# A change to a kernel

A Trainium2 kernel in raw Bass. Each change is traced through the code before it is run; then its result is given, and at the end why.

## The inputs

The reference program's inputs, by name, type and shape:

~~~text
x: float32 [2, 48, 48, 512]
L0_conv_W_qkv: float32 [512, 1536]
L0_conv_b_qkv: float32 [1536]
L0_conv_rpb: float32 [8, 13, 13]
L0_conv_W_proj: float32 [512, 512]
L0_conv_b_proj: float32 [512]
L1_conv_Wq: float32 [512, 512]
L1_conv_Wk: float32 [512, 512]
L1_conv_Wv: float32 [512, 512]
L1_conv_Wo: float32 [512, 512]
L1_conv_rel_pos_bias: float32 [95, 8]
L1_conv_particle_rel_pos_bias: float32 [31, 8]
~~~

## The kernel

This version passes the check below. Parts that the changes do not touch are left out, as marked.

~~~python
from contextlib import ExitStack
import numpy as np
import concourse.bass as bass
from concourse import mybir
F32 = mybir.dt.float32
F32R = mybir.dt.float32r
ALU = mybir.AluOpType
ACT = mybir.ActivationFunctionType
AX = mybir.AxisListType
B = 2
HW = 48
T = HW * HW
C = 512
P = 128
KC = C // P
NT = T // P
CH = 384
NCH = T // CH
EPS = 1e-5
BIG = 1e30
D0 = 32
H0 = P // D0
G0 = 2
SCALE0 = float(D0) ** -0.5
KS = 7
QR, QW = 8, 16
BR, BW = 4, 22
BAND = BR * BW
NB = HW // BR
CW = HW // QW
# ... lines 31 to 33 left out
PADR, PADC = 23, 43
OFFR, OFFC = 5, 15
TTW = 16 * 28
RUN = 15 * PADC + 28
# ... lines 38 to 43 left out
NU = HW + 3
KGW = NU * HW
NG = 2 * G0 + G1
CREDIT = 8
RING = 4
def chunks_of(keys):
# ... lines 50 to 60 stand in the diff
        _who = "a" if len(EVC) % 5 in (0, 2) else "d"
        EVC[_n, _c] = (_who, len(EVC) % 2)
        EVC_TOTAL[_who] += 1
def na_tiles():
    out = []
    for cw in range(CW):
# ... lines 67 to 79 left out
NTAB = len(NA_TABLES)
V_RING = T // (KC * BAND)
TAB_RING = 3
def build(nc, a):
    ctx = ExitStack()
    with ctx:
        def sb(name, shape, dt=F32):
            return ctx.enter_context(nc.sbuf_tensor(name, shape, dt))
        def sem(name):
            return ctx.enter_context(nc.semaphore(name))
        def overlay(*choices):
            made, largest = [], max(choices, key=lambda c: sum(int(np.prod(s[1][1:])) for s in c))
            for c in choices:
                if c is not largest:
                    with ExitStack() as scope:
                        made += [scope.enter_context(nc.sbuf_tensor(n, s, d)) for n, s, d in c]
            made += [sb(n, s, d) for n, s, d in largest]
            return {t.name: t for t in made}
        def dram(name, shape):
            return nc.dram_tensor(name, shape, F32).ap()
        res_d = dram("res_d", (P, KC, T))
        rpb_d = dram("rpb_d", (8, PADR, PADC))
# ... lines 102 to 116 stand in the diff
                     ("tab", [P, TAB_RING, 16, BW], F32)])
        KG0, TT, tmpt, tab = o["KG0"], o["TT"], o["tmpt"], o["tab"]
        KG = [KG0, KG1]
        Wg = sb("Wg", [P, KC, 3 * P])
        Wo = sb("Wo", [P, KC, C])
        Pb = sb("Pb", [P, T])
        PT = sb("PT", [P, 2, 512])
        ident = sb("ident", [P, P])
# ... lines 125 to 130 left out
        bqkv = sb("bqkv", [P, 2 * G0, 3])
# ... lines 132 to 134 left out
        mv = sb("mv", [P, KC, 2])
        gm = sb("gm", [P, KC])
        dv = sb("dv", [P, KC])
        sd = sb("sd", [P, KC])
        rstd = sb("rstd", [P, KC])
        cmax = sb("cmax", [P, 8])
# ... lines 141 to 151 stand in the diff
        s_const = sem("s_const")
        s_dram = sem("s_dram")
        s_set = sem("s_set")
        s_setp = sem("s_setp")
# ... lines 156 to 162 left out
        s_vd = sem("s_vd")
        s_bs = sem("s_bs")
        s_gp = sem("s_gp")
# ... lines 166 to 171 stand in the diff
        s_lo = sem("s_lo")
        s_vw = sem("s_vw")
        s_pv = sem("s_pv")
        s_pe = sem("s_pe")
        s_stk = [sem(f"s_stk{i}") for i in range(2)]
# ... lines 177 to 182 left out
        n_ex = sem("n_ex")
        n_tp = sem("n_tp")
        n_ev = sem("n_ev")
# ... lines 186 to 197 stand in the diff
                         "tp",
                         "eva",
                         "evd",
                         "pv",
                         "dn",
# ... lines 203 to 216 left out
        def hold(eng, semaphore, value):
            eng.wait_ge(semaphore, value)
            eng.sem_inc(s_held, 1)
# ... lines 220 to 256 left out
        def group_index(kind, b, g):
            return b * NG + g + {"na": 0, "self": G0, "causal": 2 * G0}[kind]
        def v_banks(kind):
# ... lines 260 to 265 stand in the diff
        def v_base(kind, b, g):
# ... lines 267 to 273 stand in the diff
                "na": g * (H0 // 2 * STK_NA),
                "self": g * (H0 // 2 * STK_SELF) + G0 * H0 // 2 * STK_NA,
                "causal": g * (H1 // 2 * STK_C) + G0 * H0 // 2 * (STK_NA + STK_SELF)}[kind]
        @block.sync
        def _(sp):
            def setup():
                consts = [(ident, a["ident"]), (avg, a["avg"]), (rowm, a["rowm"]), (colm, a["colm"]),
                          (bqkv, a["bqkv"]), (bproj, a["bproj"])]
                for dst, src in consts:
                    sp.dma_start(dst.ap(), src).then_inc(s_const, 16)
                sp.dma_start(YT[:, 0, 0:3 * P], a["qoh"]).then_inc(s_const, 16)
                sp.dma_start(YT[:, 1, 0:P], a["rev"]).then_inc(s_const, 16)
                sp.dma_start(YT[:, 2, 0:NU], a["tmask"]).then_inc(s_const, 16)
                n = a["relp"].shape[1]
                sp.dma_start(YT[0:8, 14, 0:n], a["relp"]).then_inc(s_const, 16)
# ... lines 289 to 330 left out
            def stack(j, slot, with_q):
                r = slice(D0 * j, D0 * j + D0)
                for i, src in enumerate((KH, KL, KH, KL)):
                    sp.dma_start(KST[D0 * i:D0 * i + D0, slot, :].bitcast(F32), src[r, :].bitcast(F32))\
                        .then_inc(s_stk[slot], 16)
                if with_q:
                    for i, src in enumerate((QH, QH, QL, QL)):
                        sp.dma_start(QS[D0 * i:D0 * i + D0, slot, :].bitcast(F32), src[r, :].bitcast(F32))\
                            .then_inc(s_stk[slot], 16)
# ... lines 340 to 342 left out
            def na(b, g):
                n0 = b * (G0 * H0 * NT) + g * (H0 * NT)
                h0 = b * (G0 * H0) + g * H0
                for j in range(H0):
                    if j >= 2:
                        hold(sp, n_sc, n0 + NT * (j - 1))
                        hold(sp, n_tab, (h0 + (j - 1)) * NTAB)
                    stack(j, j % 2, True)
                    sp.dma_start(TT[:, j % 2], tt_d[bass.ds(g * H0 + j, 1)].rearrange(
                        "o p (r c) -> p (o r) c", c=28)).then_inc(n_tt[j % 2], 16)
                stacks_end("na", b, g, H0 // 2 * STK_NA)
# ... lines 354 to 383 stand in the diff
                    for i, src in enumerate((KH, KL)):
                        sp.dma_start(KST[D1 * i:D1 * i + D1, j, :].bitcast(F32), src[r, :].bitcast(F32))\
                            .then_inc(s_stk[j], 16)
                    for i in range(2):
                        sp.dma_start(QS[D1 * i:D1 * i + D1, j, :].bitcast(F32), QH[r, :].bitcast(F32))\
                            .then_inc(s_stk[j], 16)
                stacks_end("causal", b, g, H1 // 2 * STK_C)
            def outp(b, layer):
                n0 = b * (2 * NCH * KC) + layer * NCH * KC
# ... lines 393 to 410 left out
        def _(pe):
            def mm(*args, **kw):
                return nc.tensor.matmul(*args, skip_group_check=True, **kw)
# ... lines 414 to 472 left out
            def na(b, g):
                n0 = b * (G0 * H0 * NT) + g * (H0 * NT)
                with pe.Fori(0, H0 // 2) as hp:
                    m0 = n0 + hp * (2 * NT)
                    total = 2 * NT
                    def scores(n, base=0):
                        slot, (t, cw, cls, lo, nb) = (n // NT) % 2, NA_TILES[n % NT]
                        if n % NT == 0:
                            pe.wait_ge(s_stk[slot], stk_base("na", b, g) + hp * STK_NA + STK_NA)
                        pe.wait_ge(n_ad, m0 + (CREDIT + n - RING + 1))
                        keys = KST[:, slot, :].rearrange("p (r c) -> p r c", c=HW)[
                            :, lo * BR:(lo + nb) * BR, COL0[cw]:COL0[cw] + BW]
                        bank = SC[:, (n % RING) * 512:(n % RING) * 512 + nb * BAND]
                        mm(bank, QS[:, slot, t * P:(t + 1) * P], keys, start=True, stop=True)\
                            .then_inc(n_sc, 1)
                    def pv(n):
                        t, cw, cls, lo, nb = NA_TILES[n % NT]
                        pe.wait_ge(n_ev, m0 + (n + 1))
                        pe.wait_ge(n_nr, m0 + (CREDIT + n - 1))
                        for k in range(nb):
                            last = mm(OV_NA[n % 2], PT[0:BAND, n % 2, k * P:(k + 1) * P],
                                      Vb[0:BAND, cw * NB + lo + k, :],
                                      start=(k == 0), stop=(k == nb - 1))
                        last.then_inc(n_pv, 1)
                    for n in range(2):
                        scores(n)
                    for n in range(total):
# ... lines 500 to 503 left out
                        for k in range(nb):
                            last = nc.tensor.transpose(TP[0:BAND, n % 2, k * P:(k + 1) * P],
                                                       Pb[:, (n % 4) * 512 + k * BAND:(n % 4) * 512 + (k + 1) * BAND],
                                                       ident[:, :])
                        last.then_inc(n_tp, 1)
                        if n >= 1:
                            pv(n - 1)
                    pv(total - 1)
            def transposes(chunk, slot, s, at):
                k0, w = chunk
                for k in range(0, w, P):
                    r = min(P, w - k)
# ... lines 516 to 571 stand in the diff
                tiles = [(j, i) for j in range(H1) for i in range(NT)]
                sc0 = gi * (H1 * L1_PER_HEAD)
                t0 = gi * (H1 * NT)
                ex = 0
                ev = {"a": 0, "d": 0}
                def scores(n, c):
                    j, i = tiles[n]
                    o, w = L1_CHUNKS[i][c]
                    if i == 0 and c == 0:
                        pe.wait_ge(s_stk[j], stk_base("causal", b, g) + STK_C)
                        pe.wait_ge(c_kg, gi * H1 + (j + 1))
                    r = slice(D1 * j, D1 * j + D1)
                    q = slice(i * P, (i + 1) * P)
                    bank = SC[:, o:o + w]
                    u = (HW - 1 - i * P // HW) * HW + o
                    mm(bank, QS[:, j, q], KST[:, j, o:o + w], start=True, stop=False)
                    mm(bank, QL[r, q], KH[r, o:o + w], start=False, stop=False)
                    mm(bank, qoh[:, i % 3, :], KG[j][:, u:u + w], start=False, stop=True)\
                        .then_inc(s["sc"], 1)
                def pv(n, c):
                    j, i = tiles[n]
                    if c == 0 :
                        pe.wait_ge(s["nr"], t0 + (n + CREDIT))
                    who, slot = EVC[n, c]
                    ev[who] += 1
                    pe.wait_ge(s["ev" + who], gi * EVC_TOTAL[who] + ev[who])
                    o, w = L1_CHUNKS[i][c]
                    for k in range(0, w, P):
                        rows = min(P, w - k)
                        end = o + k + rows == causal_keys(i)
                        last = mm(OV[:, 0:P], PT[0:rows, slot, k:k + P], V[0:rows, (o + k) // P, :], start=(o + k == 0), stop=end)
                    if end:
                        last.then_inc(s["pv"], 1)
# ... lines 605 to 607 left out
                for n, (j, i) in enumerate(tiles):
                    here = len(L1_CHUNKS[i])
                    ahead = len(L1_CHUNKS[tiles[n + 1][1]]) if n + 1 < len(tiles) else 0
                    for c in range(max(here, ahead)):
                        if c < here:
                            ex += 1
                            pe.wait_ge(s["ex"], sc0 + ex)
# ... lines 615 to 621 left out
                pv(*behind)
            def outp(b, layer):
                n0 = b * (2 * NCH) + layer * NCH
                pe.wait_ge(s_wo, b * 32 + 16 * (layer + 1))
                for c in range(NCH):
                    for t in range(3):
# ... lines 628 to 636 stand in the diff
                products(b, layer, NCH - 1)
            def products(b, layer, c):
                n0 = b * (2 * NCH) + layer * NCH
                pe.wait_ge(s_oy, n0 * 3 + 3 * (c + 1))
                for m in range(KC):
                    n = c * KC + m
                    if n >= 4:
                        pe.wait_ge(s_oa, n0 * KC + (CREDIT + n - 3))
                    for k in range(KC):
                        last = mm(SC[:, (n % 4) * 512:(n % 4) * 512 + CH], Wo[:, k, m * P:(m + 1) * P],
                                  yT[:, c % 2, k, :], start=(k == 0), stop=(k == KC - 1))
                    last.then_inc(s_om, 1)
            def final(b):
                for t in range(NT):
                    if t >= 2:
                        pe.wait_ge(s_fe, b * NT + (t - 1))
                    for k in range(KC):
                        last = nc.tensor.transpose(TP[:, t % 2, k * P:(k + 1) * P],
                                                   XN[:, k, t * P:(t + 1) * P], ident[:, :])
                    last.then_inc(s_ft, 1)
            run_phases(pe, setup, load, norm, proj, na, selfa, causal, outp, final)
        @block.scalar
        def _(act):
            def setup():
                act.sem_inc(s_xe, CREDIT)
# ... lines 662 to 667 stand in the diff
            def load(b):
                for t in range(0, NT, 2):
                    act.wait_ge(s_xt, b * NT + (t + 1))
                    if t:
                        act.wait_ge(s_xe, b * NT + (CREDIT + t))
                    nc.scalar.activation(XN[:, :, t * P:(t + 1) * P],
                                         TP[:, t % 2, :].rearrange("p (k n) -> p k n", k=KC),
                                         ACT.Copy).then_inc(s_xe, 1)
            def norm(b, layer):
                d0 = b * 2 + layer
                act.wait_ge(s_st, d0 * 6 + 5)
                nc.scalar.activation(sd[:, :], dv[:, :], ACT.Sqrt, bias=epst[:, 0:1]).then_inc(s_sq, 1)
            def proj(kind, b, g):
                gi = group_index(kind, b, g)
                for n in range(2 * NCH):
                    c, m = n // 2, 1 - n % 2
                    act.wait_ge(s_pq, gi * (2 * NCH) + (n + 1))
                    src = SC[:, (n % 3) * 512:(n % 3) * 512 + CH]
                    dst = (QH, KH)[m][:, c * CH:(c + 1) * CH]
# ... lines 687 to 690 left out
                    bias = bsel[:, m:m + 1]
                    if n == 0:
                        nc.scalar.activation(bsel[:, :], bqkv[:, bass.ds(g + row, 1), :].rearrange(
                            "p o n -> p (o n)"), ACT.Copy).then_inc(s_bs, 1)
                        act.wait_ge(s_bs, (b * (2 * G0) + g + (row + 1)))
                    if kind == "na" and m == 0:
                        dst = dst.rearrange("p (w r c) -> p w r c", w=CW, c=QW)
                        src = src.rearrange("p (r w c) -> p w r c", w=CW, c=QW)
                    nc.scalar.activation(dst, src, ACT.Identity, bias=bias).then_inc(s_hi, 1)
                v0 = v_base(kind, b, g)
                for n, (t0, w) in enumerate(v_banks(kind)):
                    if n % 2:
                        continue
# ... lines 704 to 713 stand in the diff
                    m0 = n0 + hp * (2 * NT)
                    def copy(n):
                        nb = NA_TILES[n % NT][4]
                        act.wait_ge(n_tp, m0 + (n + 1))
                        nc.scalar.activation(PT[0:BAND, n % 2, 0:nb * P], TP[0:BAND, n % 2, 0:nb * P],
                                             ACT.Copy).then_inc(n_ev, 1)
                    for n in range(2 * NT):
                        w = NA_TILES[n % NT][4] * BAND
                        act.wait_ge(n_nm, m0 + (n + 1))
                        p = Pb[:, (n % 4) * 512:(n % 4) * 512 + w]
                        nc.scalar.activation(p, p, ACT.Exp, bias=nmax[:, n % RING:n % RING + 1],
                                             accum_out=rsum[:, n % RING, 0:1]).then_inc(n_ex, 1)
                        if n:
# ... lines 727 to 752 stand in the diff
                tp0 = gi * (H1 * L1_PER_HEAD)
                t0 = gi * (H1 * NT)
                tp = 0
                pending = None
                def copy(n, c, count):
                    who, slot = EVC[n, c]
                    if who == "a":
                        w = -(-L1_CHUNKS[n % NT][c][1] // P) * P
                        act.wait_ge(s["tp"], tp0 + count)
                        nc.scalar.activation(PT[:, slot, 0:w], TP[:, slot, 0:w], ACT.Copy)\
                            .then_inc(s["eva"], 1)
                for n in range(H1 * NT):
                    i = n % NT
                    act.wait_ge(s["nm"], t0 + (n + 1))
                    act.wait_ge(s["dn"], t0 + (n + CREDIT - 1))
                    for c, (o, w) in enumerate(L1_CHUNKS[i]):
                        nc.scalar.activation(Pb[:, o:o + w], SC[:, o:o + w], ACT.Exp,
                                             bias=nmax[:, n % 2:n % 2 + 1],
                                             accum_out=rsum[:, n % 2, c:c + 1]).then_inc(s["ex"], 1)
# ... lines 772 to 775 left out
            def outp(b, layer):
                n0 = b * (2 * NCH) + layer * NCH
                for c in range(NCH):
                    for t in range(3):
                        n = 3 * c + t
                        act.wait_ge(s_op, n0 * 3 + (n + 1))
                        if t == 0 and c >= 2:
                            act.wait_ge(s_om, n0 * KC + KC * (c - 1))
# ... lines 784 to 796 stand in the diff
            def final(b):
                for t in range(0, NT, 2):
                    act.wait_ge(s_ft, b * NT + (t + 1))
                    if t:
                        act.wait_ge(s_fe, b * NT + t)
                    nc.scalar.activation(YT[:, t, :], TP[:, t % 2, :], ACT.Copy).then_inc(s_fe, 1)
            run_phases(act, setup, load, norm, proj, na, selfa, causal, outp, final)
        @block.vector
        def _(dve):
# ... lines 806 to 870 left out
            def proj(kind, b, g):
                gi = group_index(kind, b, g)
                for n in range(2 * NCH):
# ... lines 874 to 878 left out
                    if kind == "na" and m == 0:
                        src = src.rearrange("p (r w c) -> p w r c", w=CW, c=QW)
                        hi = hi.rearrange("p (w r c) -> p w r c", w=CW, c=QW)
                        lo = lo.rearrange("p (w r c) -> p w r c", w=CW, c=QW)
                    if kind == "causal":
                        ins = nc.vector.tensor_tensor(lo, src, hi.bitcast(F32), ALU.subtract)
                    else:
                        parts = [(lo, src, hi)] if kind != "na" or m else [
                            (lo[:, w], src[:, w], hi[:, w]) for w in range(CW)]
                        for lo_, src_, hi_ in parts:
                            ins = nc.vector.scalar_tensor_tensor(
                                out=lo_, in0=src_, scalar=bsel[:, m:m + 1], in1=hi_.bitcast(F32),
                                op0=ALU.add, op1=ALU.subtract)
                    ins.then_inc(s_lo, 1)
                v0 = v_base(kind, b, g)
                for n, (t0, w) in enumerate(v_banks(kind)):
                    if n % 2 == 0:
# ... lines 896 to 905 stand in the diff
                    m0 = n0 + hp * (2 * NT)
                    k0 = (b * (G0 * H0) + g * H0 + hp * 2) * NTAB
                    def norm_out(n):
                        e, t = n % RING, NA_TILES[n % NT][0]
                        dve.wait_ge(n_pv, m0 + (n + 1))
# ... lines 911 to 917 stand in the diff
                        tb = (n // NT) * NTAB + NA_TABLE_OF[n % NT]
                        if n >= 3:
                            norm_out(n - 3)
                        dve.wait_ge(n_sc, m0 + (n + 1))
                        hold(dve, n_tab, k0 + (tb + 1))
                        w = nb * BAND
                        nc.vector.tensor_tensor_reduce(
# ... lines 925 to 927 left out
                            op0=ALU.add, op1=ALU.max, accum_out=cmax[:, n % 2:n % 2 + 1]).then_inc(n_ad, 1)
                        dve.wait_ge(n_ad, m0 + (CREDIT + n + 1))
                        nc.vector.tensor_scalar(nmax[:, n % RING:n % RING + 1], cmax[:, n % 2:n % 2 + 1], -1.0, None,
                                                ALU.mult).then_inc(n_nm, 1)
                    for n in range(2 * NT - 3, 2 * NT):
                        norm_out(n)
            def negate_max(s, e, chunks, count):
                dve.wait_ge(s["cm"], count)
                nc.vector.tensor_reduce(nmax[:, e:e + 1], cmax[:, 0:chunks], AX.X, ALU.max, negate=True)\
                    .then_inc(s["nm"], 1)
            def finish(s, e, chunks, count, exps, mine, out):
                dve.wait_ge(s["ex"], exps)
                nc.vector.tensor_reduce(den[:, e:e + 1], rsum[:, e, 0:chunks], AX.X, ALU.add)\
                    .then_inc(s["dn"], 1)
                dve.wait_ge(s["dn"], count + CREDIT)
                nc.vector.reciprocal(rden[:, e:e + 1], den[:, e:e + 1]).then_inc(s["rd"], 1)
                dve.wait_ge(s["rd"], count)
                dve.wait_ge(s["pv"], count)
# ... lines 946 to 991 stand in the diff
                sc0 = gi * (H1 * L1_PER_HEAD)
                t0 = gi * (H1 * NT)
                for j in range(H1):
                    ps = PS[:, bass.ds(g * H1 + j, 1), :].to_broadcast([P, NU, HW])
                    ts = TS[:, bass.ds(g * H1 + j, 1), :].rearrange("p o u -> p u o").to_broadcast([P, NU, HW])
                    nc.vector.tensor_tensor(KG[j].ap().rearrange("p (u n) -> p u n", n=HW), ps, ts, ALU.add)\
                        .then_inc(c_kg, 1)
                sc = [0]
                def chunk_max(n, c):
                    o, w = L1_CHUNKS[n % NT][c]
                    sc[0] += 1
                    dve.wait_ge(s["sc"], sc0 + sc[0])
                    nc.vector.tensor_reduce(cmax[:, c:c + 1], SC[:, o:o + w], AX.X, ALU.max)\
                        .then_inc(s["cm"], 1)
                def out_of(n):
                    i, j = n % NT, n // NT
                    exps = j * L1_PER_HEAD + sum(len(L1_CHUNKS[x]) for x in range(i + 1))
                    finish(s, n % 2, len(L1_CHUNKS[i]), t0 + (n + 1), sc0 + exps, slice(j * D1, (j + 1) * D1),
                           YT[:, i, bass.ds(g * P + j * D1, D1)])
# ... lines 1011 to 1023 left out
                                nc.vector.tensor_copy(PT[:, slot, 0:w], TP[:, slot, 0:w]).then_inc(s["evd"], 1)
# ... lines 1025 to 1031 left out
            def outp(b, layer):
                n0 = b * (2 * NCH * KC) + layer * NCH * KC
                for c in range(NCH):
                    for m in range(KC):
# ... lines 1036 to 1038 left out
                        dst = XN[:, m, :].rearrange("p (c r) -> p r c", r=HW)[:, c * QR:(c + 1) * QR, :]
                        src = SC[:, (n % 4) * 512:(n % 4) * 512 + CH].rearrange("p (r c) -> p r c", c=HW)
# ... lines 1041 to 1044 left out
                        else:
                            nc.vector.tensor_tensor(dst, src, add, ALU.add).then_inc(s_oa, 1)
            def final(b):
                for t in range(1, NT, 2):
                    dve.wait_ge(s_ft, b * NT + (t + 1))
                    dve.wait_ge(s_fe, b * NT + t)
                    nc.vector.tensor_copy(YT[:, t, :], TP[:, t % 2, :]).then_inc(s_fe, 1)
            run_phases(dve, setup, load, norm, proj, na, selfa, causal, outp, final)
        @block.gpsimd
        def _(pool):
            def proj(kind, b, g):
                gi = group_index(kind, b, g)
                hold(pool, s_w, gi * 16 + 16)
# ... lines 1058 to 1063 stand in the diff
                        if t >= V_RING:
                            hold(pool, s_pv, v0 + ((t - V_RING) // 4 + 1))
                        cw, rb = t // NB, t % NB
                        grid = XN.ap().rearrange("p k (r c) -> p k r c", c=HW)
# ... lines 1068 to 1070 left out
            def na(b, g):
                h0 = b * (G0 * H0) + g * H0
                n0 = b * (G0 * H0 * NT) + g * (H0 * NT)
                for j in range(H0):
                    hold(pool, n_tt[j % 2], (b * G0 + g) * (H0 // 2 * 16) + (j // 2 + 1) * 16)
                    for x, (cw, cls, nb, n) in enumerate(NA_TABLES):
# ... lines 1077 to 1079 left out
                        nr = nb * BR
# ... lines 1081 to 1113 left out
        first = min(max(q - KS // 2, 0), HW - KS)
# ... lines 1115 to 1117 left out
        for cls, (q0, w0) in enumerate(((0, 0), (QR, QR - BR), (HW - QR, HW - QR - BR))):
# ... lines 1119 to 1135 left out
    bqkv = arr["L0_conv_b_qkv"].reshape(2, 3, 2, P).transpose(3, 0, 2, 1).reshape(P, 2 * G0, 3)
# ... lines 1137 to 1147 left out
~~~

## The check

Each version is built for the chip and then run in the instruction-level simulator with its race detector on. The run must end, and the outputs must be finite and agree with the reference within bounds. A version can fail by a data race, a semaphore race, a deadlock, NaN or inf, wrong values, a read of memory that it has not written, or a refusal by the build. The simulator fills memory that was never written with NaN and refuses most reads of bytes that still belong to an earlier tile.

## Change 1, to the kernel above

~~~diff
--- before.py
+++ after.py
@@ -50,11 +50,16 @@
     return [(c, min(512, keys - c)) for c in range(0, keys, 512)]
 SELF_CHUNKS = chunks_of(T)
 NC0 = len(SELF_CHUNKS)
+UT = CH // P
+UNITS = H0 * T // CH
+NM = UT * NC0
+PAIRS = NT // 2
+M_AT = [range(0, 3)] + [range(2 * p + 1, 2 * p + 3) for p in range(1, 7)] + [range(0)] * 2
+MT_AT = {3: 0, 6: 1, 8: 2}
 def causal_keys(i):
     return ((P * (i + 1) - 1) // HW + 1) * HW
 L1_CHUNKS = [chunks_of(causal_keys(i)) for i in range(NT)]
 L1_PER_HEAD = sum(len(c) for c in L1_CHUNKS)
-EVA0 = (0, 2)
 EVC, EVC_TOTAL = {}, {"a": 0, "d": 0}
 for _n in range(H1 * NT):
     for _c in range(len(L1_CHUNKS[_n % NT])):
@@ -102,15 +107,19 @@
         tt_d = dram("tt_d", (8, P, TTW))
         part_d = dram("part_d", (8, 2 * HW - 1))
         XN = sb("XN", [P, KC, T])
-        YT = sb("YT", [P, NT, C])
+        o = overlay([("YT", [P, NT, C], F32)],
+                    [("YA", [P, NT, G0 * P], F32), ("YC", [P, G0, T], F32)])
+        YT, YA, YC = o["YT"], o["YA"], o["YC"]
         QH, QL = sb("QH", [P, T], F32R), sb("QL", [P, T], F32R)
         KH, KL = sb("KH", [P, T], F32R), sb("KL", [P, T], F32R)
         o = overlay([("KST", [P, 2, T], F32R), ("QS", [P, 2, T], F32R)],
                     [("yT", [P, 2, KC, CH], F32)])
         KST, QS, yT = o["KST"], o["QS"], o["yT"]
         o = overlay([("Vb", [P, CW * NB, P], F32)],
+                    [("VX", [P, NT, H0, 2 * D0], F32)],
                     [("V", [P, NT, P], F32), ("KG1", [P, KGW], F32R)],
                     [("res", [P, 2, CH], F32)])
+        VX = o["VX"]
         Vb, V, KG1, res = o["Vb"], o["V"], o["KG1"], o["res"]
         o = overlay([("KG0", [P, KGW], F32R)],
                     [("TT", [P, 2, 16, 28], F32), ("tmpt", [P, 16, 28], F32),
@@ -141,11 +150,17 @@
         nmax = sb("nmax", [P, RING])
         rsum = sb("rsum", [P, RING, 8])
         den = sb("den", [P, 2])
+        um = sb("um", [P, 2])
+        MM = sb("MM", [P, 2, D0], F32R)
+        rec = sb("rec", [D0, CH])
         rden = sb("rden", [P, RING])
         bsel = sb("bsel", [P, 3])
         SC = ctx.enter_context(nc.psum_tensor("SC", [P, 5 * 512], F32))
         TP = ctx.enter_context(nc.psum_tensor("TP", [P, 2, 512], F32))
         OV = ctx.enter_context(nc.psum_tensor("OV", [P, 512], F32))
+        ST = SC[:, 0:4 * 512].rearrange("p (s k n) -> p s k n", s=2, k=2)
+        AM = [SC[:, 4 * 512:5 * 512], TP[:, 0, :]]
+        MT = TP[0:D0, 1, :]
         OV_NA = [OV[:, 0:P], SC[:, 4 * 512:4 * 512 + P]]
         s_bar = sem("s_bar")
         s_held = sem("s_held")
@@ -166,6 +181,7 @@
         s_sq = sem("s_sq")
         s_w = sem("s_w")
         s_ws = sem("s_ws")
+        s_one = sem("s_one")
         s_wo = sem("s_wo")
         s_pq = sem("s_pq")
         s_hi = sem("s_hi")
@@ -186,12 +202,23 @@
         n_pv = sem("n_pv")
         n_rd = sem("n_rd")
         n_nr = sem("n_nr")
+        f_q = [sem(f"f_q{i}") for i in range(3)]
+        f_am = sem("f_am")
+        f_cm = sem("f_cm")
+        f_um = sem("f_um")
+        f_mh = sem("f_mh")
+        f_ml = sem("f_ml")
+        f_mt = sem("f_mt")
+        f_mr = sem("f_mr")
+        f_st = sem("f_st")
+        f_ex = sem("f_ex")
+        f_pv = sem("f_pv")
+        f_rd = sem("f_rd")
+        f_nr = sem("f_nr")
         dense = {}
-        for k in "fc":
+        for k in "c":
             dense[k] = {n: sem(f"{k}_{n}") for n in
-                        ("q0",
-                         "q1",
-                         "sc",
+                        ("sc",
                          "cm",
                          "nm",
                          "ex",
@@ -260,6 +287,12 @@
             n = CW * NB if kind == "na" else NT
             return [(t, min(4, n - t)) for t in range(0, n, 4)]
         V_IMG = G0 * len(v_banks("na")) + (G0 + G1) * len(v_banks("self"))
+        def v_copy(kind, n, t0, w):
+            src = SC[:, (3 + n % 2) * 512:(3 + n % 2) * 512 + w * P]
+            if kind == "self":
+                return VX[:, t0:t0 + w, :, 0:D0], src.rearrange("p (t h n) -> p t h n", h=H0, n=D0)
+            src = src.rearrange("p (t n) -> p t n", n=P)
+            return (Vb[0:BAND, t0:t0 + w, :], src[0:BAND]) if kind == "na" else (V[:, t0:t0 + w, :], src)
         def band_tokens(t):
             return Pb[:, (t % V_RING) * KC * BAND:(t % V_RING + 1) * KC * BAND].rearrange(
                 "p (k n) -> p k n", k=KC)
@@ -267,7 +300,7 @@
             per = len(v_banks(kind))
             return b * V_IMG + g * per + {"na": 0, "self": G0 * len(v_banks("na")),
                                           "causal": G0 * (len(v_banks("na")) + per)}[kind]
-        STK_NA, STK_SELF, STK_C = 8 * 16, 4 * 16, 4 * 16
+        STK_NA, STK_SELF, STK_C = 8 * 16, 3 * 16, 4 * 16
         STK_IMG = G0 * H0 // 2 * (STK_NA + STK_SELF) + G1 * H1 // 2 * STK_C
         def stk_base(kind, b, g):
             return b * STK_IMG + {
@@ -354,30 +387,30 @@
                 for slot in range(2):
                     hold(sp, n_tt[slot], (b * G0 + g + 1) * (H0 // 2 * 16))
             def selfa(b, g):
-                s = dense["f"]
-                t0 = (b * G0 + g) * (H0 * NT)
-                def queries(j, i, waits=True):
-                    r = slice(D0 * j, D0 * j + D0)
-                    for e in range(2):
-                        if waits:
-                            hold(sp, s["sc"], (t0 + i * 2 + (NT * j + e - 1)) * NC0)
-                        for k, src in enumerate((QH, QH, QL, QL)):
-                            sp.dma_start(QS[D0 * k:D0 * k + D0, 0, e * P:(e + 1) * P].bitcast(F32),
-                                         src[r, bass.ds(i * 2 * P + e * P, P)].bitcast(F32))\
-                                .then_inc(s[f"q{e}"], 16)
-                queries(0, 0, waits=False)
-                stack(0, 0, False)
-                for j in range(H0):
-                    if j:
-                        queries(j, 0)
-                    queries(j, 1)
-                    if j + 1 < H0:
-                        stack(j + 1, (j + 1) % 2, False)
-                    with sp.Fori(2, NT // 2) as i:
-                        queries(j, i)
+                u0 = (b * G0 + g) * UNITS
+                def keys(j):
+                    for i, src in enumerate((KH, KL, KH)):
+                        sp.dma_start(KST[D0 * i:D0 * i + D0, j % 2, :].bitcast(F32),
+                                     src[D0 * j:D0 * j + D0, :].bitcast(F32)).then_inc(s_stk[j % 2], 16)
+                def queries(u):
+                    j, c, slot = u // NCH, u % NCH, u % 3
+                    for i, src in enumerate((QH, QH, QL)):
+                        sp.dma_start(QS[D0 * i:D0 * i + D0, 0, slot * CH:(slot + 1) * CH].bitcast(F32),
+                                     src[D0 * j:D0 * j + D0, c * CH:(c + 1) * CH].bitcast(F32))\
+                            .then_inc(f_q[slot], 16)
+                queries(0)
+                keys(0)
+                queries(1)
+                queries(2)
+                keys(1)
+                for u in range(3, UNITS):
+                    hold(sp, f_st, (u0 + (u - 2)) * PAIRS)
+                    queries(u)
+                    if u % NCH == 2 and u // NCH + 1 < H0:
+                        keys(u // NCH + 1)
                 stacks_end("self", b, g, H0 // 2 * STK_SELF)
-                for e in range(2):
-                    hold(sp, s[f"q{e}"], (t0 + H0 * NT) * 32)
+                for slot in range(3):
+                    hold(sp, f_q[slot], (b * G0 + g + 1) * (UNITS // 3 * 48))
             def causal(b, g):
                 for j in range(H1):
                     r = slice(D1 * j, D1 * j + D1)
@@ -516,56 +549,63 @@
                     last = nc.tensor.transpose(TP[0:r, slot, k:k + P], Pb[:, k0 + k:k0 + k + r], ident[:, :])
                 last.then_inc(s["tp"], 1)
             def selfa(b, g):
-                s = dense["f"]
-                t0 = (b * G0 + g) * (H0 * NT)
-                k0 = stk_base("self", b, g)
-                def scores(t, head, e, c):
-                    if c == 0:
-                        pe.wait_ge(s[f"q{e}"], (t0 + t - e) * 32 + 64)
-                        for slot in range(2):
-                            pe.wait_ge(s_stk[slot], k0 + (head + 1 + (1 - slot)) // 2 * STK_SELF)
-                    o, w = SELF_CHUNKS[c]
-                    ins = mm(SC[:, o:o + w], QS[:, 0, e * P:(e + 1) * P], KST.ap().rearrange(
-                        "p s t -> p (s t)")[:, bass.ds((head % 2) * T + o, w)], start=True, stop=True)
-                    ins.then_inc(s["sc"], 1)
-                def pv(t, head, e, c, n_a, n_d):
-                    if c == 0:
-                        pe.wait_ge(s["nr"], t0 + t + CREDIT)
-                    if c in EVA0:
-                        pe.wait_ge(s["eva"], n_a)
-                    else:
-                        pe.wait_ge(s["evd"], n_d)
-                    o, w = SELF_CHUNKS[c]
-                    for k in range(0, w, P):
-                        last = mm(OV[:, 0:P], PT[:, (e * NC0 + c) % 2, k:k + P], V[:, (o + k) // P, :],
-                                  start=(o + k == 0), stop=(o + k == T - P))
-                    if c == NC0 - 1:
-                        last.then_inc(s["pv"], 1)
-                def counts(t, c):
-                    na_ = sum(1 for x in EVA0 if x <= c)
-                    return (t0 + t) * len(EVA0) + na_, (t0 + t) * (NC0 - len(EVA0)) + (c + 1 - na_)
-                def pair(i, first, last):
-                    for e in range(2):
-                        t = i * 2 + e
-                        head = t // NT
-                        for c in range(NC0):
-                            pe.wait_ge(s["ex"], (t0 + t) * NC0 + (c + 1))
-                            transposes(SELF_CHUNKS[c], (e * NC0 + c) % 2, s, None)
-                            if not (last and e == 1):
-                                scores(t + 1, (t + 1) // NT, 1 - e, c)
-                            if c > 0:
-                                pv(t, head, e, c - 1, *counts(t, c - 1))
-                            elif not (first and e == 0):
-                                pv(t - 1, (t - 1) // NT, 1 - e, NC0 - 1, *counts(t - 1, NC0 - 1))
-                pairs = H0 * NT // 2
-                for c in range(NC0):
-                    scores(0, 0, 0, c)
-                pair(0, True, False)
-                with pe.Fori(1, pairs - 1) as i:
-                    pair(i, False, False)
-                pair(pairs - 1, False, True)
-                t = H0 * NT - 1
-                pv(t, H0 - 1, 1, NC0 - 1, *counts(t, NC0 - 1))
+                gi = b * G0 + g
+                u0 = gi * UNITS
+                def maximum(u, n):
+                    slot, j = u % 3, u // NCH
+                    if n == 0:
+                        pe.wait_ge(f_q[slot], gi * (UNITS // 3 * 48) + (u // 3 + 1) * 48)
+                        if u % NCH == 0:
+                            pe.wait_ge(s_stk[j % 2], stk_base("self", b, g) + (j // 2 + 1) * STK_SELF)
+                    pe.wait_ge(f_cm, (u0 + u) * NM + (CREDIT + n - 1))
+                    i, (o, w) = n // NC0, SELF_CHUNKS[n % NC0]
+                    q0 = slot * CH + i * P
+                    mm(AM[(u * NM + n) % 2][:, 0:w], QS[0:3 * D0, 0, q0:q0 + P],
+                       KST[0:3 * D0, j % 2, o:o + w], start=True, stop=True).then_inc(f_am, 1)
+                def rows(u, i):
+                    pe.wait_ge(f_ml, (u0 + u) * UT + (i + 1))
+                    pe.wait_ge(f_mr, (u0 + u) * UT + (CREDIT + i))
+                    nc.tensor.transpose(MT[:, i * P:(i + 1) * P], MM[:, (u * UT + i) % 2, :].bitcast(F32),
+                                        ident[:, :]).then_inc(f_mt, 1)
+                def scores(u, p):
+                    slot, j = u % 3, u // NCH
+                    n = u * PAIRS + p
+                    if p == 0:
+                        pe.wait_ge(f_mr, (u0 + u) * UT + (CREDIT + UT))
+                    pe.wait_ge(f_ex, u0 * PAIRS + (CREDIT + n - 1))
+                    for k in range(2):
+                        t = 2 * p + k
+                        last = mm(ST[:, n % 2, k, 0:CH], KST[:, j % 2, t * P:(t + 1) * P],
+                                  QS[:, 0, slot * CH:(slot + 1) * CH], start=True, stop=True)
+                    last.then_inc(f_st, 1)
+                def pv(u, p):
+                    n = u * PAIRS + p
+                    pe.wait_ge(f_ex, u0 * PAIRS + (CREDIT + n + 1))
+                    if p == 0:
+                        pe.wait_ge(f_nr, u0 + (CREDIT + u))
+                    for k in range(2):
+                        t = 2 * p + k
+                        last = mm(OV[0:2 * D0, 0:CH], VX[:, t, u // NCH, :],
+                                  Pb[:, (n % 3) * 2 * CH + k * CH:(n % 3) * 2 * CH + (k + 1) * CH],
+                                  start=(t == 0), stop=(t == NT - 1))
+                    last.then_inc(f_pv, 1)
+                for n in range(NM):
+                    maximum(0, n)
+                for i in range(UT):
+                    rows(0, i)
+                for u in range(UNITS):
+                    for p in range(PAIRS):
+                        scores(u, p)
+                        if u + 1 < UNITS:
+                            for n in M_AT[p]:
+                                maximum(u + 1, n)
+                            if p in MT_AT:
+                                rows(u + 1, MT_AT[p])
+                        if p:
+                            pv(u, p - 1)
+                        elif u:
+                            pv(u - 1, PAIRS - 1)
+                pv(UNITS - 1, PAIRS - 1)
             def causal(b, g):
                 s = dense["c"]
                 gi = b * G1 + g
@@ -628,9 +668,10 @@
                         n = 3 * c + t
                         if n >= 2:
                             pe.wait_ge(s_oy, n0 * 3 + (n - 1))
-                        for k in range(KC):
+                        for k in range(KC if layer else G0):
                             last = nc.tensor.transpose(TP[:, n % 2, k * P:(k + 1) * P],
-                                                       YT[:, n, k * P:(k + 1) * P], ident[:, :])
+                                                       (YT if layer else YA)[:, n, k * P:(k + 1) * P],
+                                                       ident[:, :])
                         last.then_inc(s_op, 1)
                     if c > 0:
                         products(b, layer, c - 1)
@@ -662,6 +703,8 @@
                 for s in dense.values():
                     act.sem_inc(s["nr"], CREDIT)
                     act.sem_inc(s["dn"], CREDIT)
+                for s in (f_cm, f_mr, f_ex, f_pv, f_nr):
+                    act.sem_inc(s, CREDIT)
                 act.sem_inc(n_ad, CREDIT)
                 act.sem_inc(n_nr, CREDIT)
                 act.sem_inc(s_oa, CREDIT)
@@ -704,10 +747,7 @@
                     act.wait_ge(s_pv, v0 + (n + 1))
                     if n:
                         act.wait_ge(s_pe, v0 + n)
-                    rows, dst = (BAND, Vb) if kind == "na" else (P, V)
-                    nc.scalar.activation(dst[0:rows, t0:t0 + w, :], SC[0:rows, (3 + n % 2) * 512:
-                                         (3 + n % 2) * 512 + w * P].rearrange("p (t n) -> p t n", n=P),
-                                         ACT.Copy).then_inc(s_pe, 1)
+                    nc.scalar.activation(*v_copy(kind, n, t0, w), ACT.Copy).then_inc(s_pe, 1)
             def na(b, g):
                 n0 = b * (G0 * H0 * NT) + g * (H0 * NT)
                 with act.Fori(0, H0 // 2) as hp:
@@ -727,26 +767,13 @@
                             copy(n - 1)
                     copy(2 * NT - 1)
             def selfa(b, g):
-                s = dense["f"]
-                t0 = (b * G0 + g) * (H0 * NT)
-                with act.Fori(0, H0 * NT // 2) as i:
-                    for e in range(2):
-                        t = t0 + i * 2 + e
-                        act.wait_ge(s["nm"], t + 1)
-                        act.wait_ge(s["dn"], t + (CREDIT - 1))
-                        for c in range(NC0 + 1):
-                            if c < NC0:
-                                o, w = SELF_CHUNKS[c]
-                                nc.scalar.activation(Pb[:, o:o + w], SC[:, o:o + w], ACT.Exp,
-                                                     bias=nmax[:, e:e + 1],
-                                                     accum_out=rsum[:, e, c:c + 1]).then_inc(s["ex"], 1)
-                            k = c - 1
-                            if k in EVA0:
-                                act.wait_ge(s["tp"], t * NC0 + (k + 1))
-                                o, w = SELF_CHUNKS[k]
-                                sl = (e * NC0 + k) % 2
-                                nc.scalar.activation(PT[:, sl, 0:w], TP[:, sl, 0:w], ACT.Copy)\
-                                    .then_inc(s["eva"], 1)
+                n0 = (b * G0 + g) * (UNITS * PAIRS)
+                for n in range(UNITS * PAIRS):
+                    act.wait_ge(f_st, n0 + (n + 1))
+                    act.wait_ge(f_pv, n0 + (CREDIT + n - 2))
+                    nc.scalar.activation(
+                        Pb[:, (n % 3) * 2 * CH:(n % 3 + 1) * 2 * CH].rearrange("p (k n) -> p k n", k=2),
+                        ST[:, n % 2, :, 0:CH], ACT.Exp).then_inc(f_ex, 1)
             def causal(b, g):
                 s = dense["c"]
                 gi = b * G1 + g
@@ -784,13 +811,14 @@
                         src = TP[:, n % 2, :].rearrange("p (k n) -> p k n", k=KC)
                         dst = yT[:, c % 2, :, t * P:(t + 1) * P]
                         if layer == 0:
-                            for k in range(KC):
-                                if k < G0:
-                                    d_ = yT[:, c % 2, k, :].rearrange("p (r w c) -> p w r c", w=CW, c=QW)[:, t]
-                                    s_ = src[:, k, :].rearrange("p (r c) -> p r c", c=QW)
-                                else:
-                                    d_, s_ = dst[:, k, :], src[:, k, :]
+                            for k in range(G0):
+                                d_ = yT[:, c % 2, k, :].rearrange("p (r w c) -> p w r c", w=CW, c=QW)[:, t]
+                                s_ = src[:, k, :].rearrange("p (r c) -> p r c", c=QW)
                                 ins = nc.scalar.activation(d_, s_, ACT.Identity, bias=bqkv[:, k, 2:3])
+                            if t < G0:
+                                k = G0 + t
+                                ins = nc.scalar.activation(yT[:, c % 2, k, :], YC[:, t, c * CH:(c + 1) * CH],
+                                                           ACT.Identity, bias=bqkv[:, k, 2:3])
                             ins.then_inc(s_oy, 1)
                         else:
                             nc.scalar.activation(dst, src, ACT.Copy).then_inc(s_oy, 1)
@@ -896,10 +924,7 @@
                         continue
                     dve.wait_ge(s_pv, v0 + (n + 1))
                     dve.wait_ge(s_pe, v0 + n)
-                    rows, dst = (BAND, Vb) if kind == "na" else (P, V)
-                    nc.vector.tensor_copy(dst[0:rows, t0:t0 + w, :], SC[0:rows, (3 + n % 2) * 512:
-                                          (3 + n % 2) * 512 + w * P].rearrange("p (t n) -> p t n", n=P))\
-                        .then_inc(s_pe, 1)
+                    nc.vector.tensor_copy(*v_copy(kind, n, t0, w)).then_inc(s_pe, 1)
             def na(b, g):
                 n0 = b * (G0 * H0 * NT) + g * (H0 * NT)
                 with dve.Fori(0, H0 // 2) as hp:
@@ -911,7 +936,7 @@
                         nc.vector.reciprocal(rden[:, e:e + 1], rsum[:, e, 0:1]).then_inc(n_rd, 1)
                         dve.wait_ge(n_rd, m0 + (n + 1))
                         nc.vector.tensor_scalar(
-                            YT[:, t, bass.ds(g * P + hp * (2 * D0) + (n // NT) * D0, D0)],
+                            YA[:, t, bass.ds(g * P + hp * (2 * D0) + (n // NT) * D0, D0)],
                             OV_NA[n % 2][:, bass.ds(hp * (2 * D0) + (n // NT) * D0, D0)], rden[:, e:e + 1], None, ALU.mult).then_inc(n_nr, 1)
                     for n in range(2 * NT):
                         t, cw, cls, lo, nb = NA_TILES[n % NT]
@@ -946,46 +971,52 @@
                 nc.vector.tensor_scalar(out, OV[:, mine], rden[:, e:e + 1], None, ALU.mult)\
                     .then_inc(s["nr"], 1)
             def selfa(b, g):
-                s = dense["f"]
-                t0 = (b * G0 + g) * (H0 * NT)
-                def chunk_max(t, c):
-                    o, w = SELF_CHUNKS[c]
-                    dve.wait_ge(s["sc"], (t0 + t) * NC0 + (c + 1))
-                    nc.vector.tensor_reduce(cmax[:, c:c + 1], SC[:, o:o + w], AX.X, ALU.max)\
-                        .then_inc(s["cm"], 1)
-                def copy(t, e, c):
-                    if c in EVA0:
+                gi = b * G0 + g
+                u0 = gi * UNITS
+                nc.vector.memset(MM.ap().bitcast(F32), 0.0)
+                def maximum(u, n):
+                    i, (o, w) = n // NC0, SELF_CHUNKS[n % NC0]
+                    dve.wait_ge(f_am, (u0 + u) * NM + (n + 1))
+                    nc.vector.tensor_reduce(cmax[:, n % NC0:n % NC0 + 1], AM[(u * NM + n) % 2][:, 0:w],
+                                            AX.X, ALU.max).then_inc(f_cm, 1)
+                    if n % NC0 < NC0 - 1:
                         return
-                    o, w = SELF_CHUNKS[c]
-                    sl = (e * NC0 + c) % 2
-                    dve.wait_ge(s["tp"], (t0 + t) * NC0 + (c + 1))
-                    nc.vector.tensor_copy(PT[:, sl, 0:w], TP[:, sl, 0:w]).then_inc(s["evd"], 1)
-                def out_of(t, e):
-                    head = t // NT
-                    finish(s, e, NC0, t0 + t + 1, (t0 + t) * NC0 + NC0, bass.ds(head * D0, D0),
-                           YT[:, bass.ds(t % NT, 1), bass.ds(head * D0 + g * P + G0 * P, D0)].rearrange(
-                               "p o c -> p (o c)"))
-                def pair(i, first, last):
-                    for e in range(2):
-                        t = i * 2 + e
-                        ahead = not (last and e == 1)
-                        for c in range(NC0):
-                            copy(t, e, c)
-                            if ahead:
-                                chunk_max(t + 1, c)
-                            if c == 0 and not (first and e == 0):
-                                out_of(t - 1, 1 - e)
-                        if ahead:
-                            negate_max(s, 1 - e, NC0, (t0 + t) * NC0 + 2 * NC0)
-                for c in range(NC0):
-                    chunk_max(0, c)
-                negate_max(s, 0, NC0, t0 * NC0 + NC0)
-                pairs = H0 * NT // 2
-                pair(0, True, False)
-                with dve.Fori(1, pairs - 1) as i:
-                    pair(i, False, False)
-                pair(pairs - 1, False, True)
-                out_of(H0 * NT - 1, 1)
+                    e, t = (u * UT + i) % 2, (u0 + u) * UT + (i + 1)
+                    dve.wait_ge(f_cm, (u0 + u) * NM + (CREDIT + n + 1))
+                    nc.vector.tensor_reduce(um[:, e:e + 1], cmax[:, 0:NC0], AX.X, ALU.max, negate=True)\
+                        .then_inc(f_um, 1)
+                    dve.wait_ge(f_um, t)
+                    nc.vector.tensor_copy(MM[:, e, 0:1], um[:, e:e + 1]).then_inc(f_mh, 1)
+                    dve.wait_ge(f_mh, t)
+                    nc.vector.tensor_tensor(MM[:, e, 1:2], um[:, e:e + 1], MM[:, e, 0:1].bitcast(F32),
+                                            ALU.subtract).then_inc(f_ml, 1)
+                def rows(u, i):
+                    q0 = (u % 3) * CH + i * P
+                    dve.wait_ge(f_mt, (u0 + u) * UT + (i + 1))
+                    nc.vector.tensor_copy(QS[3 * D0:4 * D0, 0, q0:q0 + P], MT[:, i * P:(i + 1) * P])\
+                        .then_inc(f_mr, 1)
+                def out_of(u):
+                    j, c = u // NCH, u % NCH
+                    dve.wait_ge(f_pv, (u0 + u) * PAIRS + (CREDIT + PAIRS))
+                    nc.vector.reciprocal(rec[:, :], OV[D0:2 * D0, 0:CH]).then_inc(f_rd, 1)
+                    dve.wait_ge(f_rd, u0 + (u + 1))
+                    nc.vector.tensor_tensor(
+                        YC[D0 * j:D0 * j + D0, bass.ds(g, 1), c * CH:(c + 1) * CH].rearrange("p o n -> p (o n)"),
+                        OV[0:D0, 0:CH], rec[:, :], ALU.mult).then_inc(f_nr, 1)
+                for n in range(NM):
+                    maximum(0, n)
+                for i in range(UT):
+                    rows(0, i)
+                for u in range(UNITS):
+                    for p in range(PAIRS):
+                        if u + 1 < UNITS:
+                            for n in M_AT[p]:
+                                maximum(u + 1, n)
+                            if p in MT_AT:
+                                rows(u + 1, MT_AT[p])
+                        if p == 0 and u:
+                            out_of(u - 1)
+                out_of(UNITS - 1)
             def causal(b, g):
                 s = dense["c"]
                 gi = b * G1 + g
@@ -1058,6 +1089,13 @@
                 q = Wg[:, :, 0:P]
                 scale = SCALE1 if kind == "causal" else SCALE0
                 nc.gpsimd.tensor_scalar(q, q, scale, None, ALU.mult).then_inc(s_ws, 1)
+                if kind == "self":
+                    o0 = (b * G0 + g) * 3
+                    hold(pool, s_ws, gi + 1)
+                    nc.gpsimd.memset(VX[:, :, :, D0:2 * D0], 1.0).then_inc(s_one, 1)
+                    for slot in range(2):
+                        hold(pool, s_one, o0 + (slot + 1))
+                        nc.gpsimd.memset(KST[3 * D0:4 * D0, slot, :].bitcast(F32), 1.0).then_inc(s_one, 1)
                 if kind == "na":
                     v0 = v_base(kind, b, g)
                     for t in range(CW * NB):
~~~

### Trace

1. Inventory in diff order.
- Constants: UT=384/128=3, NC0=5 (2304 in 512s), NM=15, UNITS=4*2304/384=24, PAIRS=9; the tables M_AT and MT_AT.
- Buffers: YA/YC over YT; VX over Vb, V+KG1 and res; new um, MM (2 slots of 32 columns) and rec.
- PSUM views: ST is SC banks 0-3, AM is SC bank 4 and TP bank 0, MT is TP bank 1 on rows 0-31.
- Semaphores: s_one, f_q[3] and the f_* set; the dense "f" set is gone.
- v_copy writes VX for "self". STK_SELF is 48.
- SP selfa: keys and queries on QS slots u%3. PE selfa: maximum, rows, scores, pv.
- outp: layer 0 reads YA and YC. ACT: credits and the exp loop. DVE: YA in na, selfa rewritten. Pool: ones into VX and KST rows 96-127.

2. Space. YA is 18*256*4=18432 bytes and YC 2*2304*4=18432, together 36864, equal to YT's 18*512*4. VX is 18*4*64*4=18432, below V+KG1 (9216+9792=19008). New plain buffers are 8+256+1536=1800 bytes. The growth is small and the total cannot be formed from the printed lines.

3. Schedule tables. M_AT[0] is 0..2, and p=1..6 gives 3,4 up to 13,14: 15 items, with nine entries in all. MT_AT places row 0 at p=3 (maxima 0..8 issued, 0..4 needed), row 1 at p=6 and row 2 at p=8. Counts agree.

4. SP. Each `queries(u)` adds 48 to f_q[u%3]. PE waits for `gi * 384 + (u // 3 + 1) * 48`: u=0 gives 48, u=3 gives 96, u=23 gives 384. Can queries(3) overwrite slot 0 too soon? `hold(sp, f_st, (u0 + (u - 2)) * PAIRS)` is 9 at u=3, all scores of unit 0. For keys, u=8 loads head 2 after f_st reaches 54, which is all of head 0. Each slot receives two heads of 48, equal to the 96 in stk_base.

5. PSUM of the pairs. `scores` waits for f_ex >= CREDIT+n-1, so exps 0..n-2 are finished and ST[n%2] is free. ACT waits for f_pv >= CREDIT+n-2, so pv 0..n-3 are finished and Pb slot n%3 is free. pv(n) waits for exp n. At n=0 and n=1 the credits open the waits; at n=215 the same distances hold.

6. OV. Can pv(u,0) start over OV while DVE reads it? `pe.wait_ge(f_nr, u0 + (CREDIT + u))` demands all u earlier out_of calls. DVE calls out_of(u-1) at p=0 after maxima 0..2, and PE issues pv(u-1,8) at p=0 after the same maxima. There is no cycle. RAW on rec is closed by f_rd.

7. AM. The maximum with running index g waits for f_cm >= CREDIT+g-1, so reductions 0..g-2 are finished and the bank g%2 is free. MT: the transpose of row r waits for f_mr >= CREDIT+r, so DVE has left TP bank 1. No bank conflict appears there.

8. Operands. PE transposes [128,32] into 32 partitions. DVE writes QS rows 96-127 from PSUM rows 0-31; both starts are on quadrant boundaries. The final tensor_tensor takes only OV from PSUM, with rec in SBUF. The columns of MM beyond 0 and 1 come from the memset; DVE later waits for f_cm of reductions issued after it, and that queue is strict FIFO in the Trainium skill's PSUM page. The extra contraction rows add mh+ml with KST ones, which is minus the maximum.

9. Pool. s_one runs o0+1, o0+2, o0+3. No printed wait asks for o0+3 before PE reads KST rows 96-127. The phase barrier in run_phases is left out, so nothing is concluded from this.

10. MM's two slots. The writer is `nc.vector.tensor_copy(MM[:, e, 0:1], um[:, e:e + 1])` with e=(u*UT+i)%2, followed by the write of column 1. The reader is PE `rows`, from `MM[:, (u * UT + i) % 2, :]`, incrementing f_mt. Does DVE wait for f_mt of row r-2 before writing row r? Inside `maximum` the only waits are f_am, f_cm, f_um and f_mh. None names f_mt, so protection by that semaphore must come from DVE's own `rows`, called earlier in program order.

11. Steady state, unit u+1. Row 0 becomes final at p=2 (n=4), row 1 at p=4 (n=9), row 2 at p=6 (n=14). DVE runs rows(u+1,0), with its f_mt wait, at p=3, before row 2 reuses that slot at p=6. Row 0 of the next unit shares a slot with row 1 of the previous one, whose f_mt was met at p=6 of the previous trip. Row 1 reuses the slot of the old row 2, waited for at p=8. The loop is ordered.

12. Prologue, u=0. DVE runs
`for n in range(NM): maximum(0, n)` and only then `for i in range(UT): rows(0, i)`.
So n=4 writes MM slot 0 (row 0), n=9 writes slot 1 (row 1), and n=14 writes slot 0 again (row 2), before any f_mt wait. PE also issues all 15 maxima and then rows(0,0), which waits for f_ml >= u0*3+1 and f_mr >= u0*3+CREDIT, and reads slot 0.

13. Does something else order PE's read of slot 0 before DVE's write for row 2? DVE at n=14 waits for f_am >= u0*15+15. That increment belongs to the last maximum matmul, which precedes the transpose on PE, so it says nothing of the transpose. The f_cm, f_um and f_mh waits are on DVE's own increments. In the other direction, PE's f_ml wait for row 0 needs only the first increment, so it does not put the read after row 2's write either. The read by rows(0,0) and the write by row 2 are concurrent in both directions.

14. Consequence. The transpose probably runs while DVE still reduces the last 256 columns, so the value may well be right. Even a mixed slot mainly shifts the subtracted maximum, which cancels in the ratio. The missing ordering is present on every schedule, at each selfa call. Later traffic on slot 0 (rows(0,2)) waits for f_ml >= 3 and is in order.

15. Layer 0 outp. Chunk c transposes YA for G0 blocks, and t=0,1 copy YC blocks; the last instruction of each t increments s_oy. YC receives all four heads' 32 rows and all six chunks. No unwritten bytes show.

16. Weighing. Waits and counts close without a deadlock, and shapes look legal. The unprinted barrier and the space total remain minor risks. The certain fault is the unordered write of MM slot 0 for row 2 against the PE transpose of row 0 in the prologue. The race detector is expected to report it at the first selfa phase, before any comparison of outputs.

Verdict before the run: it fails with a data race (chance of passing: 6 in 100).

### Result

The version failed with a data race.

~~~text
RaceCondition: Single-core race (core 0)
WRITE(MM) without proper synchronization with prior op READ(MM) which is PE instruction #1802, but this WRITE is only synchronized with PE instructions through #1801.
Prior Instruction I-2389 :  PE Matmult wait:S[f_mr]>=R[PE_tmp_2386] out=[dt.float32@TP_set+512:[[1024, 32], [1, 128]]] in=[dt.float32@ident_set:[[128, 128], [1, 128]], dt.float32@MM_set:[[64, 128], [1, 32]]] start_tensor_calc=True stop_tensor_calc=True is_transpose=True tile_size=(128, 32) tile_position=(0, 0)  update:S[f_mt]++1
Current Instruction I-12839 : DVE TensorCopy wait:S[f_um]>=R[DVE_tmp_12836] out=[dt.float32r@MM_set:[[64, 128], [1, 1]]] in=[dt.float32@um_set:[[2, 128], [1, 1]]]  update:S[f_mh]++1
~~~

## Trying a fix

Steps 12 and 13 found this: the PE transpose, #1802, updates f_mt; DVE's MM copy, holding only f_um, is synchronized through #1801. The copy needs an f_mt wait for row r-2. Step 9's s_one may be a gap too; Pool and PE get one wait each.

~~~diff
--- before.py
+++ after.py
@@ -573,4 +573,6 @@
                     if p == 0:
                         pe.wait_ge(f_mr, (u0 + u) * UT + (CREDIT + UT))
+                        if u == 0:
+                            pe.wait_ge(s_one, gi * 3 + 3)
                     pe.wait_ge(f_ex, u0 * PAIRS + (CREDIT + n - 1))
                     for k in range(2):
@@ -987,4 +989,6 @@
                         .then_inc(f_um, 1)
                     dve.wait_ge(f_um, t)
+                    if u * UT + i >= 2:
+                        dve.wait_ge(f_mt, (u0 + u) * UT + (i - 1))
                     nc.vector.tensor_copy(MM[:, e, 0:1], um[:, e:e + 1]).then_inc(f_mh, 1)
                     dve.wait_ge(f_mh, t)
@@ -1097,4 +1101,5 @@
                         hold(pool, s_one, o0 + (slot + 1))
                         nc.gpsimd.memset(KST[3 * D0:4 * D0, slot, :].bitcast(F32), 1.0).then_inc(s_one, 1)
+                    hold(pool, s_one, o0 + 3)
                 if kind == "na":
                     v0 = v_base(kind, b, g)
~~~

At row 2 of unit 0 DVE waits for f_mt to reach u0*3+1. PE issues that transpose after maximum 14, whose reduction precedes the new wait, so no cycle forms. Later rows find the count already met. The s_one waits match three increments per call. No space is added. Remaining risks are a hidden fault at a phase boundary, in layer 0 outp, or in the numerical result; a pass is more likely than not. Chance of passing: 77 in 100.

The patched version passed the check.

The pass confirms the `f_mt` wait, which cures the race; the patched version was not run on a chip. DVE gives up writing row 2 in the prologue before PE has read row 0. Calling `s_one` a gap guesses at left-out lines: no run tested those waits alone, and they may be more order than needed.

## Why change 1 failed

The rule that decides the case comes from the message: a write must be ordered after the prior read of the same bytes. Before the change `selfa` had no MM; the negated row maximum went to ACT through `nmax`, and the slots came with the change.

The Trainium skill's architecture overview says engines synchronise only through semaphores, so a chip has the same hazard. Whether its timing would ever show it is not run.

The trace in hindsight. The verdict before the run was right, by the real cause. Steps 10, 12 and 13 decided it.

Step 11 is false in "Row 0 becomes final at p=2 (n=4)": `M_AT[1]` is range(3, 5), so n=4 falls at p=1. Its conclusion stands, because `f_mt` for row 0 is awaited at p=3 and the slot is reused at p=6.

Step 2 formed no total; the pass closes that doubt for the check. Step 9 left the phase barrier open. The patched version adds the `s_one` waits, so its pass does not show whether the left-out lines sufficed. Step 14's guess that the value may well be right is not run.

To carry over. When a two-slot buffer is handed from DVE to PE, check the prologue separately from the steady loop: if it produces three rows before the first wait on the reader's semaphore, the third write reuses slot 0, and it races unless some other chain of waits orders it after the read.
